# A change to a kernel

A Trainium2 kernel in raw Bass. Each change is traced through the code before it is run; then its result is given, and at the end why.

## The inputs

From the reference program:

~~~python
kernel_name = 'mk_xattn_ffn_d2_seqx_r8_2e4a65'
~~~

The reference program's inputs, by name, type and shape:

~~~text
x: float32 [16, 128, 128]
ctx_768: float32 [16, 128, 96]
L0_xattn_wq: float32 [128, 128]
L0_xattn_bq: float32 [128]
L0_xattn_wk: float32 [96, 128]
L0_xattn_bk: float32 [128]
L0_xattn_wv: float32 [96, 128]
L0_xattn_bv: float32 [128]
L0_xattn_wo: float32 [128, 128]
L0_xattn_bo: float32 [128]
L0_ffn_gate_w: float32 [8, 128]
L0_ffn_We: float32 [8, 128, 128]
L1_xattn_Wq: float32 [128, 1024]
L1_xattn_Wk: float32 [96, 1024]
L1_xattn_Wv: float32 [96, 1024]
L1_xattn_Wo: float32 [1024, 128]
L1_xattn_bo: float32 [128]
L1_xattn_q_down: float32 [128, 32]
L1_xattn_q_up: float32 [32, 1024]
L1_xattn_q_alpha: float32 [1]
L1_xattn_k_down: float32 [96, 32]
L1_xattn_k_up: float32 [32, 1024]
L1_xattn_k_alpha: float32 [1]
L1_xattn_v_down: float32 [96, 32]
L1_xattn_v_up: float32 [32, 1024]
L1_xattn_v_alpha: float32 [1]
L1_xattn_o_down: float32 [1024, 32]
L1_xattn_o_up: float32 [32, 128]
L1_xattn_o_alpha: float32 [1]
L1_xattn_Wk_ipa: float32 [96, 1024]
L1_xattn_Wv_ipa: float32 [96, 1024]
L1_ffn_router_w1: float32 [128, 128]
L1_ffn_router_w2: float32 [128, 16]
L1_ffn_w1: float32 [16, 128, 256]
L1_ffn_w2: float32 [16, 128, 256]
L1_ffn_w3: float32 [16, 256, 128]
~~~

## The kernel

This version passes the check below. Parts that the changes do not touch are left out, as marked.

~~~python
from contextlib import ExitStack
import concourse.bass as bass
from concourse import mybir
F32 = mybir.dt.float32
BF16 = mybir.dt.bfloat16
I32 = mybir.dt.int32
ALU = mybir.AluOpType
ACT = mybir.ActivationFunctionType
X = mybir.AxisListType.X
B, S, D = 16, 128, 128
C = 96
H = 16
D0 = D // H
D1 = 64
ID = H * D1
RANK = 32
IPA = 4
ORG = S - IPA
# ... lines 19 to 24 left out
NCH = H // CH
BANK = 512
def named(make, prefix, names):
    return type(prefix, (), {name: make(f"{prefix}_{name}") for name in names.split()})
def after(eng, sem, value):
    if not isinstance(value, int) or value >= 1:
        eng.wait_ge(sem, value)
def there(b):
    return not isinstance(b, int) or 0 <= b < B
# ... lines 34 to 49 left out
def build_program(nc, T, out):
    with ExitStack() as ctx:
        def sb(name, shape, dt=F32):
            return ctx.enter_context(nc.sbuf_tensor(name, shape, dt))
        def sem(name):
            return ctx.enter_context(nc.semaphore(name))
        bank = [ctx.enter_context(nc.psum_tensor(f"bank{n}", [128, BANK], F32)) for n in range(8)]
        MAXB = bank[0]
        SCB = bank[1:3]
        OB = bank[3:5]
        PB = bank[5:7]
        TB = bank[7]
        def blocks(b_, rows=128):
            return b_[0:rows, :].rearrange("p (g n) -> p g n", g=CH)
# ... lines 64 to 70 stand in the diff
        stats = sb("stats", [128, B, 6])
        mv = sb("mv", [128, B, 2])
        veps = sb("veps", [128, B])
        rstd = sb("rstd", [128, B, 1])
        class Arena:
            def __init__(self, name, size):
# ... lines 77 to 80 left out
            def take(self, shape, dt=F32):
                rows, dims = shape[0], shape[1:]
                n = 1
                for d in dims:
                    n *= d
                words = n if dt in (F32, I32) else n // 2
                assert self.at + words <= self.size, (self.at + words, self.size)
                flat = self.tile[0:rows, self.at:self.at + words]
                self.at += words
                if dt != F32:
                    flat = flat.bitcast(dt)
                letters = "abcde"[:len(dims)]
                return flat.rearrange(f"p ({' '.join(letters)}) -> p {' '.join(letters)}",
                                      **dict(zip(letters, dims)))
        early = Arena("early", 15872)
# ... lines 96 to 101 left out
        qT = sb("qT", [128, 2, 128])
        q_bf = sb("q_bf", [128, 2, 128], BF16)
        kT = wide.take([128, 2, H, S])
        x_bf = sb("x_bf", [128, 2, 128], BF16)
        k_bf = late.take([128, 2, H, 128], BF16)
        qm = early.take([128, 2, H, 128])
# ... lines 108 to 114 stand in the diff
        negmax = sb("negmax", [128, 128], BF16)
        negmaxT = sb("negmaxT", [128, 2, 128], BF16)
        pT = sb("pT", [128, 2, CH, 128])
        rsum = sb("rsum", [128, 2, H])
        o = wide.take([128, 2, ID])
        oT = wide.take([128, 2, 8, 128])
        attn1_slots = late.at
        wq0 = early.take([D, D])
        wk0 = early.take([C, D])
        bq0 = sb("bq0", [128, 1])
# ... lines 125 to 132 stand in the diff
        lower = sb("lower", [128, E0, E0])
        ys = early.take([128, 2, E0, D])
        ysum = sb("ysum", [128, 2, D])
        attn0_end, early.at = early.at, 0
        xn0 = early.take([128, B, D])
        xT0 = early.take([128, B, 128])
        lg = early.take([128, B, E0])
        beat = early.take([128, B, E0, E0])
        tie = early.take([128, B, E0, E0])
        nbeat = early.take([128, B, E0])
        top0 = early.take([128, B])
        ew = early.take([128, B, E0])
        wsum = early.take([128, B])
        ffn_w = early.take([128, B, E0])
        downT = early.take([RANK, 3 + 8, 128])
        ctx_ipaT = early.take([C, B * IPA])
        assert early.at <= attn0_slots
        early.at = attn0_end
        wq1 = late.take([D, ID])
        wk1 = late.take([C, ID])
# ... lines 153 to 166 stand in the diff
        up = late.take([RANK, 3, ID])
        up_o = late.take([RANK, D])
        ctx_ipa = late.take([B * IPA, C])
        assert late.at <= attn1_slots
        late.at = late_end
        wki, wvi = o[0:C, 0, :], o[0:C, 1, :]
# ... lines 173 to 175 left out
        early.again()
        rw1 = early.take([D, D])
        rw2 = early.take([D, E1])
        rw2_wide = early.take([D, 8 * (D + E1)])
        ew1 = early.take([D, 4, F1])
        ew2 = early.take([D, 4, F1])
        ew3 = early.take([128, 4, F1 // 128, D])
        count_i = early.take([128, 128], I32)
        count = early.take([128, 128])
        eo_all = early.take([128, B, EG, D])
        xn_all = early.take([128, B, D])
# ... lines 187 to 191 left out
        late.at = late_mark
# ... lines 193 to 198 left out
        ex_max = sb("ex_max", [128, 2, 1])
        ex_sum = sb("ex_sum", [128, 2, 1])
        top = sb("top", [128, 2, CAP])
        top_at = sb("top_at", [128, 2, CAP], mybir.dt.uint32)
        top_at_f = sb("top_at_f", [128, 2, CAP])
        slot_at = sb("slot_at", [128, B, EG])
# ... lines 205 to 211 stand in the diff
        A = named(sem, "a", "ctx_in xn tr xc_T qk qm km v q_sb k_sb v_sb q_bf k_bf smax maxed negT negT_sb "
                            "score exp pv rsum o oTr oT_sb proj x_new stats")
        F = named(sem, "f", "gate_tr gateT lower xn tr xT logit step ex slot y ys0 ys1 ysum x_new stats")
        W = named(sem, "w", "turned downT alpha zeros made taken out back")
        Z = named(sem, "z", "ctx_in xn tr xc_T x_bf k0 k1 k2 k3 v0 v1 k0_sb k1_sb k2_sb k3_sb v0_sb v1_sb k_bf "
                            "smax maxed negT negT_sb score exp pv rsum o oTr0 oTr1 oT_sb proj x_new stats "
                            "ipa_score ipa_step ipa_sub ipa_exp ipa_p ipa_turn ipa_pT")
        R = named(sem, "r", "wide count xn tr xT hid h logit step ex turned slot")
        G = named(sem, "g", "xn row turned oh got xg")
        X1 = named(sem, "x", "w0 w1 w2 w3 gv silu h eo eo_act eo_dve")
        w_in = (X1.w0, X1.w1, X1.w2, X1.w3)
        Y = named(sem, "y", "sum x_new stored")
        FOLDS = 19
        def fold_bank(s):
            return OB[s] if s < 2 else bank[(6, 7, 0, 5)[(s - 2) % 4]]
# ... lines 227 to 229 left out
        def act_exp(act, Z, keys, width, b, j):
            act.wait_ge(Z.score, b * NCH + j + 1)
            after(act, Z.pv, b * NCH + j - 1)
            act.activation(pT[0:keys, j % 2, :, :], blocks(SCB[j % 2], keys), ACT.Exp,
                           scale=float(width) ** -0.5).then_inc(Z.exp, 1)
        def dve_max(dve, Z, f, j, column, keys):
            dve.wait_ge(Z.smax, f * NCH + j + 1)
# ... lines 237 to 245 stand in the diff
        def dve_residual(dve, Z, t, add):
            dve.tensor_tensor(x_all[:, t, :], add, x_all[:, t, :], ALU.add).then_inc(Z.x_new, 1)
            dve.wait_ge(Z.x_new, t + 1)
        def dve_stats(dve, Z, t):
            dve.bn_stats(stats[:, t, :], x_all[:, t, :]).then_inc(Z.stats, 1)
        def pe_transpose_in(pe, Z, to, f, uf, freed):
            pe.wait_ge(Z.xn, f + 1)
            pe.wait_ge(Z.ctx_in, f + 1)
            after(pe, Z.v_sb, freed)
            pe.transpose(to[:, 0:128], xn[:, uf, :], ident[:, :])
            pe.transpose(to[0:C, 128:256], ctx_in[:, uf, :], ident[:, :]).then_inc(Z.tr, 1)
        def act_transposed_in(act, Z, of, f, uf):
            act.wait_ge(Z.tr, f + 1)
            act.activation(xT[:, uf, :], of[:, 0:128], ACT.Copy).then_inc(Z.xc_T, 1)
            act.activation(cT[:, uf, :], of[0:C, 128:256], ACT.Copy).then_inc(Z.xc_T, 1)
        def pool_ctx(pool, Z, b, u):
            after(pool, Z.tr, b - 1)
# ... lines 263 to 272 left out
        def eo_got(q, half, n):
            return bank[4 + 2 * (q % 2) + half][32 * n:32 * n + 32, 0:2 * D].rearrange("p (k d) -> p k d", k=2)
        def eo_rows(g, q, half, n):
            return eo_all[32 * q:32 * q + 32, :, :, :].rearrange("p (h k n) g d -> p h n g k d", h=2, k=2)[:, half, n, g, :, :]
        @block.sync
        def _(sp):
            def load(first, end, x_done, ctx_done):
                sp.dma_start(x_all[:, first:end, :], T["x"][first:end, :, :].rearrange("b s d -> s b d")).then_inc(x_done, 16)
                sp.dma_start(ctx_all[:, first:end, :], T["ctx_768"][first:end, :, :].rearrange("b s c -> s b c"))\
                    .then_inc(ctx_done, 16)
            load(0, 2, got.x0, got.ctx0)
            sp.dma_start(wq0[:, :], T["L0_xattn_wq"]).then_inc(got.attn0, 16)
            sp.dma_start(wk0[:, :], T["L0_xattn_wk"]).then_inc(got.attn0, 16)
            for bias, name in ((bq0, "L0_xattn_bq"), (bk0, "L0_xattn_bk")):
# ... lines 287 to 301 stand in the diff
            for n, (name, rows) in enumerate((("q", D), ("k", C), ("v", C))):
                sp.dma_start(down[0:rows, n, :], T[f"L1_xattn_{name}_down"]).then_inc(got.attn1, 16)
                sp.dma_start(up[:, n, :], T[f"L1_xattn_{name}_up"]).then_inc(got.attn1, 16)
            sp.dma_start(down_o[:, :, :], T["L1_xattn_o_down"].rearrange("(c p) r -> p c r", p=128)).then_inc(got.attn1, 16)
            sp.dma_start(up_o[:, :], T["L1_xattn_o_up"]).then_inc(got.attn1, 16)
            sp.dma_start(ctx_ipa[:, :], T["ctx_768"][:, ORG:S, :].rearrange("b j c -> b j c")).then_inc(got.attn1, 16)
            sp.dma_start(wki[:, :], T["L1_xattn_Wk_ipa"]).then_inc(got.attn1, 16)
            sp.dma_start(wvi[:, :], T["L1_xattn_Wv_ipa"]).then_inc(got.attn1, 16)
# ... lines 310 to 313 left out
            for c in range(8):
                sp.dma_start(ipa_v[8 * c:8 * c + 8, :, :], ipa_v_dram[:, :, c, :].rearrange("b r n -> r b n"))\
                    .then_inc(W.back, 16)
            engines_meet(sp, 2)
            sp.dma_start(rw1[:, :], T["L1_ffn_router_w1"]).then_inc(got.route, 16)
            sp.dma_start(rw2[:, :], T["L1_ffn_router_w2"]).then_inc(got.route, 16)
            def expert_weights(e, q):
                for slot, w in ((ew1, "L1_ffn_w1"), (ew2, "L1_ffn_w2")):
                    sp.dma_start(slot[:, q, :], T[w][e, :, :]).then_inc(w_in[q], 16)
                sp.dma_start(ew3[:, q, :, :], T["L1_ffn_w3"].rearrange("e (c p) n -> e p c n", p=128)[e, :, :, :])\
# ... lines 324 to 338 left out
        def _(pool):
            pool.memset(minus_half[:, :], -0.5).then_inc(made.consts, 1)
            pool.memset(ident[:, :], 0.0).then_inc(made.ident, 1)
            pool.memset(ident_bf[:, :], 0.0).then_inc(made.ident, 1)
            pool.wait_ge(made.ident, 2)
# ... lines 344 to 350 stand in the diff
                pool.affine_select(out=hmask[:, :], in_=hmask[:, :], compare_op=ALU.is_ge, fill=0.0, base=base,
                                   pattern=[[-D0 * way, H]], channel_multiplier=way).then_inc(made.hmask, 1)
            pool.memset(negmax[:, :], 0.0).then_inc(made.consts, 1)
            def rstds(n, first, end):
                pool.wait_ge(ln.veps, 2 * n - 1 if first == 0 else 2 * n)
# ... lines 356 to 361 left out
            pool.memset(pick[:, :, :], 0.0).then_inc(made.pick, 1)
            pool.wait_ge(made.pick, 1)
            pool.affine_select(out=pick[:, :, :], in_=pick[:, :, :], compare_op=ALU.not_equal, fill=1.0,
                               base=0, pattern=[[-1, H], [0, 128]], channel_multiplier=1).then_inc(made.pick, 1)
# ... lines 366 to 380 left out
            pool.wait_ge(W.made, 19)
# ... lines 382 to 385 left out
            def body(b, u):
                f, uf = b + 1, 1 - u
# ... lines 388 to 399 left out
            pool.tensor_copy(rw2_wide[:, :].rearrange("p (b n) -> p b n", b=8)[:, :, 0:E1],
                             rw2[:, :].unsqueeze(1).broadcast_to((D, 8, E1))).then_inc(R.wide, 1)
# ... lines 402 to 404 left out
            def body(b, u):
                pool.wait_ge(R.tr, 4)
                after(pool, G.got, b - 1)
                pool.tensor_copy(xn[:, u, :], xn_all[:, b, :]).then_inc(G.xn, 1)
            body(0, 0)
            body(1, 1)
            with pool.Fori(0, B // 2 - 1) as i:
                body(i * 2 + 2, 0)
                body(i * 2 + 3, 1)
            engines_meet(pool, 4)
# ... lines 415 to 420 stand in the diff
            def variances(stats_done, n, first, end):
                dve.wait_ge(stats_done, end)
                for b in range(first, end):
                    dve.bn_aggr(mv[:, b, :], stats[:, b, :]).then_inc(ln.mv, 1)
                dve.wait_ge(ln.mv, (n - 1) * B + end)
# ... lines 426 to 434 left out
            dve.wait_ge(got.attn0, 16 * 8)
            dve.wait_ge(made.consts, 2)
            dve.wait_ge(made.hmask, 3)
            def norm(t, ut):
                dve.wait_ge(A.pv, t * NCH + NCH)
# ... lines 440 to 446 stand in the diff
                if isinstance(b, int) and b == 0:
                    first_statistics(2, B, got.x)
                if there(t):
                    norm(t, uo)
                if there(f):
                    dve.wait_ge(A.q_sb, f + 1)
                    dve.tensor_tensor(qm[:, uo, :, :], qT[:, uo, :].unsqueeze(1).broadcast_to((128, H, 128)),
                                      hmask[:, :].unsqueeze(2).broadcast_to((128, H, 128)), ALU.mult)\
                        .then_inc(A.qm, 1)
                    dve.wait_ge(A.v, f + 1)
                    dve.tensor_tensor(vm[:, uo, :, :, 0:D0],
# ... lines 458 to 460 left out
                if there(t):
                    dve.wait_ge(A.proj, t + 1)
                    dve_residual(dve, A, t, TB[:, 0:D])
                if there(f):
                    dve_max(dve, A, f, 0, 0, S)
                if there(t):
                    dve_stats(dve, A, t)
# ... lines 468 to 474 stand in the diff
                    dve_xn(dve, A, b + 2, u)
            pipelined(dve, body, lambda: variances(A.stats, 2, 0, B - 2))
            variances(A.stats, 2, B - 2, B)
            engines_meet(dve, 1)
            dve.wait_ge(F.gate_tr, 1)
            dve.tensor_copy(gateT[:, :], TB[:, 0:E0]).then_inc(F.gateT, 1)
# ... lines 481 to 496 left out
            step(dve.tensor_tensor(ew[:, :, :], lg[:, :, :], top0[:, :].unsqueeze(2).broadcast_to(each), ALU.subtract))
            mine = lg[:, :, :].unsqueeze(3).broadcast_to(pairs)
            other = lg[:, :, :].unsqueeze(2).broadcast_to(pairs)
            step(dve.tensor_tensor(tie[:, :, :, :], other, mine, ALU.is_ge))
            step(dve.tensor_tensor(tie[:, :, :, :], tie[:, :, :, :], lower[:, :, :].unsqueeze(1).broadcast_to(pairs),
# ... lines 502 to 509 left out
            step(dve.tensor_tensor(ffn_w[:, :, :], ew[:, :, :], wsum[:, :].unsqueeze(2).broadcast_to(each), ALU.mult))
            def body(b, u):
                t, half = b - 1, E0 // 2
                if there(b):
                    dve.wait_ge(F.y, b + 1)
                    dve.tensor_tensor(ys[:, u, half:E0, :], blocks((SCB, OB)[u][1]),
                                      ffn_w[:, b, half:E0].unsqueeze(2).broadcast_to((128, half, D)), ALU.mult)\
# ... lines 517 to 540 left out
            def norm(b, u, j):
                dve.wait_ge(Z.pv, b * NCH + j + 1)
                got_o = OB[j % 2][:, 0:CH * (D1 + 1)].rearrange("p (h d) -> p h d", h=CH)
                sums = rsum[:, u, CH * j:CH * j + CH]
                dve.reciprocal(sums, got_o[:, :, D1]).then_inc(Z.rsum, 1)
                dve.wait_ge(Z.rsum, b * NCH + j + 1)
                dve.tensor_tensor(o[:, u, CH * D1 * j:CH * D1 * (j + 1)].rearrange("p (h d) -> p h d", h=CH),
                                  got_o[:, :, 0:D1], sums.unsqueeze(2).broadcast_to((128, CH, D1)), ALU.mult)\
                    .then_inc(Z.o, 1)
            def ipa_scores(f, uf):
                dve.wait_ge(Z.ipa_score, f + 1)
                sc = TB[:, 0:H * IPA].rearrange("p (h j) -> p h j", h=H)
                dve.tensor_reduce(ipa_max[:, uf, :], sc, X, ALU.max).then_inc(Z.ipa_step, 1)
                dve.wait_ge(Z.ipa_step, f * 3 + 1)
                dve.tensor_tensor(ipa_s[:, uf, :, :], sc, ipa_max[:, uf, :].unsqueeze(2).broadcast_to((128, H, IPA)),
                                  ALU.subtract).then_inc(Z.ipa_sub, 1)
            def ipa_norm(f, uf):
                dve.wait_ge(Z.ipa_exp, f + 1)
                dve.tensor_reduce(ipa_sum[:, uf, :], ipa_s[:, uf, :, :], X, ALU.add).then_inc(Z.ipa_step, 1)
                dve.wait_ge(Z.ipa_step, f * 3 + 2)
                dve.reciprocal(ipa_sum[:, uf, :], ipa_sum[:, uf, :]).then_inc(Z.ipa_step, 1)
                dve.wait_ge(Z.ipa_step, f * 3 + 3)
                dve.tensor_tensor(ipa_s[:, uf, :, :], ipa_s[:, uf, :, :],
                                  ipa_sum[:, uf, :].unsqueeze(2).broadcast_to((128, H, IPA)), ALU.mult)\
                    .then_inc(Z.ipa_p, 1)
            def body(b, u):
                f, t, uo = b + 1, b - 1, 1 - u
                if there(t):
                    norm(t, uo, 3)
# ... lines 570 to 573 left out
                if there(b):
                    norm(b, u, 0)
# ... lines 576 to 579 left out
                if there(t):
                    dve.wait_ge(Z.proj, t + 1)
                    dve_residual(dve, Z, t, TB[:, 0:D])
# ... lines 583 to 587 left out
                    dve.wait_ge(Z.v0, f + 1)
                    dve.tensor_copy(v1[0:ORG, uo, 0:8, 0:D1], PB[0][0:ORG, :].rearrange("p (h d) -> p h d", h=8))\
                        .then_inc(Z.v0_sb, 1)
                if there(b):
                    norm(b, u, 1)
                if there(f):
# ... lines 594 to 605 stand in the diff
            variances(Z.stats, 4, B - 2, B)
            engines_meet(dve, 3)
            for b in range(B):
                if b in (0, B - 2):
                    dve.wait_ge(ln.rstd, 7 if b == 0 else 8)
                dve.tensor_scalar(xn_all[:, b, :], x_all[:, b, :], mv[:, b, 0:1], rstd[:, b, :],
                                  ALU.subtract, ALU.mult).then_inc(R.xn, 1)
            steps = 0
            def ready():
                nonlocal steps
                after(dve, R.step, steps - 1)
# ... lines 617 to 658 left out
            for t in range(2):
                dve.wait_ge(R.turned, t + 1)
                for n, to in enumerate((slot_at, slot_w)):
                    dve.tensor_copy(to[:, 8 * t:8 * t + 8, :],
# ... lines 663 to 666 left out
            def body(b, u):
                after(dve, G.turned, b - 1)
# ... lines 669 to 701 left out
        def _(act):
            act.preload_act_table(ACT.Exp)
            act.wait_ge(got.attn0, 16 * 8)
            act.wait_ge(made.hmask, 3)
            def body(b, u):
                f, uf = b + 1, 1 - u
                if there(f):
                    act_transposed_in(act, A, PB[1], f, uf)
                if there(b):
                    act_exp(act, A, S, D0, b, 0)
                if there(f):
                    act.wait_ge(A.qk, f + 1)
                    act.activation(qT[:, uf, :], PB[0][:, 0:128], ACT.Identity, bias=bq0[:, :])\
                        .then_inc(A.q_sb, 1)
                    act.activation(q_bf[:, uf, :], PB[0][:, 0:128], ACT.Identity, bias=bq0[:, :])\
                        .then_inc(A.q_bf, 1)
                    act.activation(kT[:, uf, 0, :], PB[0][:, 128:256], ACT.Identity, bias=bk0[:, :])\
                        .then_inc(A.k_sb, 1)
                    act.wait_ge(A.k_sb, f + 1)
                    for h in range(H):
                        if h == 8 and there(b):
                            act_exp(act, A, S, D0, b, 1)
                        ins = act.activation(km_bf[:, uf, h, :], kT[:, uf, 0, :], ACT.Copy, scale=hmask[:, h:h + 1])
# ... lines 725 to 733 left out
            act.wait_ge(got.attn1, 16 * 20)
# ... lines 735 to 743 left out
            def take(s):
                act.wait_ge(W.made, s + 1)
                got_w = fold_bank(s)
                if s < 2:
                    to, got_w = wq1T[:, 4 * s:4 * s + 4, :], blocks(got_w)
                elif s < 4:
                    to = wk1T[:, 4 * (s - 2):4 * (s - 2) + 4, :]
                    got_w = got_w[:, 0:4 * C].rearrange("p (c k) -> p c k", c=4)
                elif s < 6:
                    to, got_w = wv1[:, 512 * (s - 4):512 * (s - 4) + 512], got_w[0:C, :]
                elif s < 8:
                    to, got_w = wo1[:, 4 * (s - 6):4 * (s - 6) + 4, :], blocks(got_w)
                elif s < 12:
                    n = s - 8
                    to = mT[:, :, :].rearrange("c (n g t) d -> c n t g d", n=2, t=2)[:, n // 2, n % 2, :, :]
                    got_w = blocks(got_w, C)
                elif s == 12:
                    to, got_w = ctx_ipaT[:, :], got_w[0:C, 0:B * IPA]
                elif s < 15:
                    if s == 13:
                        act.wait_ge(W.zeros, 2)
                    to, got_w = (ipa_kT, ipa_vT)[s - 13], got_w[:, :].rearrange("p (c b j) -> p c b j", c=8, b=B)
                    act.activation(to[0:64, :, :, 0, :], got_w[0:64, :, :, :], ACT.Copy)
                    to, got_w = to[64:128, :, :, 1, :], got_w[64:128, :, :, :]
                elif s < 17:
                    n = s - 15
                    to = ipa_k[:, :, 32 * n:32 * n + 32].rearrange("p b (c r) -> p c b r", c=4)
                    got_w = got_w[:, :].rearrange("p (c b r) -> p c b r", c=4, b=B)
                else:
                    to, got_w = ipa_v_rows[:, 4 * (s - 17):4 * (s - 17) + 4, :], blocks(got_w)
                act.activation(to, got_w, ACT.Copy).then_inc(W.taken, 1)
            take(0)
            take(1)
            for n in range(4):
                act.wait_ge(F.tr, n + 1)
                act.activation(xT0[:, 4 * n:4 * n + 4, :], blocks((TB, MAXB)[n % 2]), ACT.Copy).then_inc(F.xT, 1)
# ... lines 780 to 785 left out
            for b in range(B):
                act.wait_ge(F.y, b + 1)
                after(act, F.ysum, b - 1)
                for e in range(E0 // 2):
                    act.activation(ys[:, b % 2, e, :], blocks((SCB, OB)[b % 2][0])[:, e, :], ACT.Copy,
# ... lines 791 to 794 left out
            def body(b, u):
                f, t, uo = b + 1, b - 1, 1 - u
                if there(f):
                    act_transposed_in(act, Z, TB, f, uo)
# ... lines 799 to 802 left out
                if there(t):
                    for half, done in enumerate((Z.oTr0, Z.oTr1)):
                        act.wait_ge(done, t + 1)
                        act.activation(oT[:, uo, 4 * half:4 * half + 4, :], blocks(PB[half]), ACT.Copy)\
# ... lines 807 to 809 left out
                if there(f):
# ... lines 811 to 813 left out
                    for n, (done, copied, other) in enumerate(((Z.k1, Z.k1_sb, Z.k0_sb), (Z.k3, Z.k3_sb, Z.k2_sb))):
# ... lines 815 to 819 left out
                        after(act, Z.smax, (f - 1) * NCH)
# ... lines 821 to 841 left out
            def body(b, u):
                t = b - 1
                if there(b):
                    act.wait_ge(G.turned, b + 1)
                    after(act, G.got, b - 1)
# ... lines 847 to 859 left out
            def silus(e, g, q):
                for c in range(2):
                    act.wait_ge(X1.gv, 2 * e + c + 1)
                    after(act, X1.h, 2 * e + c - 1)
# ... lines 864 to 868 left out
                for n in range(4):
                    ins = act.activation(eo_rows(g, q, 0, n), eo_got(q, 0, n), ACT.Copy)
                ins.then_inc(X1.eo_act, 1)
            act.drain().then_inc(X1.eo_act, 2)
            experts(act, silus, body)
# ... lines 874 to 880 stand in the diff
                after(pe, A.maxed, f * NCH + j)
                pe.matmul(blocks(MAXB), q_bf[:, uf, :], km_bf[:, uf, CH * j:CH * j + CH, :],
                          start=True, stop=True).then_inc(A.smax, 1)
            def scores(b, u, j):
                if isinstance(b, int) and b == 0:
                    pe.wait_ge(made.pick, 2)
                if j == 0:
                    pe.wait_ge(A.negT_sb, b + 1)
                    pe.wait_ge(A.qm, b + 1)
                    pe.wait_ge(A.k_sb, b + 1)
                after(pe, A.exp, b * NCH + j - 1)
                for g in range(CH):
                    h = CH * j + g
                    to = blocks(SCB[j % 2])[:, g, :]
                    pe.matmul(to, pick[0:H, h, :], negmaxT[0:H, u, :], start=True, stop=False)
                    mm = pe.matmul(to, kT[:, u, 0, :], qm[:, u, h, :], start=False, stop=True)
                mm.then_inc(A.score, 1)
            def values(b, u, j):
                pe.wait_ge(A.exp, b * NCH + j + 1)
                if isinstance(b, int) and b == 0:
                    pe.wait_ge(made.vm, 2)
                if j == 0:
                    pe.wait_ge(A.v_sb, b + 1)
                    after(pe, A.o, b - 1)
                half = j // 2
                for g in range(CH):
                    h = CH * (j % 2) + g
                    own = vm[:, u, half, :, :].rearrange("p h c -> p (h c)")[:, 128 * h:128 * h + 128]
                    mm = pe.matmul(OB[u][:, half * 128:half * 128 + 128], own, pT[:, j % 2, g, :],
                                   start=(h == 0), stop=(h == 7))
                mm.then_inc(A.pv, 1)
            def body(b, u):
# ... lines 913 to 917 left out
                if there(f):
                    pe.wait_ge(A.xc_T, 2 * f + 2)
                    after(pe, A.km, f * NCH)
                    pe.matmul(PB[0][:, 0:128], wq0[:, :], xT[:, uo, :], start=True, stop=True)
                    pe.matmul(PB[0][:, 128:256], wk0[:, :], cT[:, uo, :], start=True, stop=True).then_inc(A.qk, 1)
                    pe.matmul(PB[1][:, 0:D], cT[:, uo, :], wv0[:, :], start=True, stop=True).then_inc(A.v, 1)
                if there(b):
                    scores(b, u, 1)
                if there(t):
# ... lines 927 to 935 stand in the diff
                    maxima(f, uo, 0)
                if there(b):
                    scores(b, u, 2)
                if there(f):
                    maxima(f, uo, 1)
                if there(b):
                    values(b, u, 1)
# ... lines 943 to 948 left out
                if there(b):
                    values(b, u, 2)
                if there(f):
                    after(pe, A.x_new, f - 1)
                    pe.wait_ge(A.maxed, f * NCH + NCH)
                    pe.matmul(TB[0:H, 0:128], negmax[:, 0:H], ident_bf[:, :], start=True, stop=True)\
                        .then_inc(A.negT, 1)
                if there(b):
                    values(b, u, 3)
# ... lines 958 to 960 left out
            pe.transpose(TB[:, 0:E0], gate_in[:, :], ident[0:E0, 0:E0]).then_inc(F.gate_tr, 1)
            pe.wait_ge(got.attn1, 16 * 20)
            for n, rows in enumerate((D, C, C)):
                mm = pe.transpose(PB[0][0:RANK, 128 * n:128 * n + rows], down[0:rows, n, :], ident[0:rows, 0:rows])
            mm.then_inc(W.turned, 1)
            for n in range(2):
                for c in range(4):
                    mm = pe.transpose(blocks(SCB[n], RANK)[:, c, :], down_o[:, 4 * n + c, :], ident[:, :])
                mm.then_inc(W.turned, 1)
            def turned_weights(n, w, part, rows, to):
                for c in range(4):
                    block_c = slice(128 * (4 * n + c), 128 * (4 * n + c) + 128)
                    pe.matmul(to[:, rows * c:rows * c + rows], w[:, block_c], ident[0:rows, 0:rows], start=True, stop=False)
                    mm = pe.matmul(to[:, rows * c:rows * c + rows], up[:, part, block_c], downT[:, part, 0:rows],
                                   start=False, stop=True)
                return mm
            def fold(s):
                to = fold_bank(s)
                if s >= 6:
                    pe.wait_ge(W.taken, s - 3)
                if s < 2:
                    mm = turned_weights(s, wq1, 0, D, to)
                elif s < 4:
                    mm = turned_weights(s - 2, wk1, 1, C, to)
                elif s < 6:
                    part = slice(512 * (s - 4), 512 * (s - 4) + 512)
                    pe.matmul(to[0:C, :], ident[0:C, 0:C], wv1[:, part], start=True, stop=False)
                    mm = pe.matmul(to[0:C, :], downT[:, 2, 0:C], up[:, 2, part], start=False, stop=True)
                elif s < 8:
                    for c in range(4):
                        n = 4 * (s - 6) + c
                        pe.matmul(blocks(to)[:, c, :], ident[:, :], wo1[:, n, :], start=True, stop=False)
                        mm = pe.matmul(blocks(to)[:, c, :], downT[:, 3 + n, :], up_o[:, :], start=False, stop=True)
                elif s < 12:
                    n = s - 8
                    rows = slice(D1 * (n % 2), D1 * (n % 2) + D1)
                    for g in range(CH):
                        c = CH * (n // 2) + g
                        mm = pe.matmul(blocks(to, C)[:, g, :], wk1T[rows, c, :], wq1T[rows, c, :], start=True, stop=True)
                elif s == 12:
                    mm = pe.transpose(to[0:C, 0:B * IPA], ctx_ipa[:, :], ident[0:B * IPA, 0:B * IPA])
                elif s < 15:
                    pe.wait_ge(W.taken, 13)
                    for c in range(8):
                        mm = pe.matmul(to[:, 64 * c:64 * c + 64], (wki, wvi)[s - 13][:, 128 * c:128 * c + 128],
                                       ctx_ipaT[:, :], start=True, stop=True)
                elif s < 17:
                    pe.wait_ge(W.taken, 14)
                    for c in range(4):
                        n = 4 * (s - 15) + c
                        mm = pe.matmul(blocks(to)[:, c, :], wq1T[:, n, :], ipa_kT[:, n, :, :, :], start=True, stop=True)
                else:
                    pe.wait_ge(W.taken, 15)
                    for c in range(4):
                        n = 4 * (s - 17) + c
                        mm = pe.matmul(blocks(to)[:, c, :], ipa_vT[:, n, :, :, :], wo1[:, n, :], start=True, stop=True)
                mm.then_inc(W.made, 1)
# ... lines 1018 to 1026 left out
            for n in range(4):
                pe.wait_ge(F.xn, 4 * n + 4)
                after(pe, F.xT, n - 1)
                for k in range(4):
                    mm = pe.transpose(blocks((TB, MAXB)[n % 2])[:, k, :], xn0[:, 4 * n + k, :], ident[:, :])
# ... lines 1032 to 1040 left out
            for b in range(B):
# ... lines 1042 to 1044 left out
                for half in range(2):
                    mm = pe.matmul(blocks((SCB, OB)[b % 2][half]), xT0[:, b, :], we[:, 4 * half:4 * half + 4, :],
# ... lines 1047 to 1051 left out
            def maxima(f, uf, j):
# ... lines 1053 to 1055 left out
                after(pe, Z.maxed, f * NCH + j)
                pe.matmul(blocks(MAXB)[:, :, 0:ORG], x_bf[:, uf, :], k_bf[:, uf, CH * j:CH * j + CH, 0:ORG],
                          start=True, stop=True).then_inc(Z.smax, 1)
            def scores(b, u, j):
                if j == 0:
                    for s in (Z.negT_sb, Z.k0_sb, Z.k1_sb, Z.k2_sb, Z.k3_sb):
                        pe.wait_ge(s, b + 1)
                after(pe, Z.exp, b * NCH + j - 1)
                for g in range(CH):
                    h = CH * j + g
                    to = blocks(SCB[j % 2], ORG)[:, g, :]
                    pe.matmul(to, pick[0:H, h, 0:ORG], negmaxT[0:H, u, :], start=True, stop=False)
                    mm = pe.matmul(to, kT[:, u, h, 0:ORG], xT[:, u, :], start=False, stop=True)
                mm.then_inc(Z.score, 1)
            def values(b, u, j):
                pe.wait_ge(Z.exp, b * NCH + j + 1)
                if j == 0:
                    pe.wait_ge(Z.v0_sb, b + 1)
                    pe.wait_ge(Z.v1_sb, b + 1)
                after(pe, Z.o, b * NCH + j - 1)
                for g in range(CH):
                    mm = pe.matmul(OB[j % 2][:, (D1 + 1) * g:(D1 + 1) * (g + 1)], pT[0:ORG, j % 2, g, :],
                                   v1[0:ORG, u, CH * j + g, :], start=True, stop=True)
                mm.then_inc(Z.pv, 1)
            def keys(n, uf, f, done, freed_by):
                after(pe, *freed_by)
                for g in range(CH):
                    mm = pe.matmul(blocks(PB[n % 2])[:, g, 0:ORG], mT[:, CH * n + g, :], cT[:, uf, 0:ORG],
                                   start=True, stop=True)
                mm.then_inc(done, 1)
            def body(b, u):
                f, t, uo = b + 1, b - 1, 1 - u
# ... lines 1088 to 1094 stand in the diff
                    scores(b, u, 0)
                if there(t):
                    pe.wait_ge(Z.o, t * NCH + NCH)
                    pe.wait_ge(Z.v0_sb, t + 2) if there(b) else None
                    pe.wait_ge(Z.v1_sb, t + 2) if there(b) else None
                    for half, done in enumerate((Z.oTr0, Z.oTr1)):
                        for c in range(4):
                            n = 4 * half + c
                            mm = pe.transpose(blocks(PB[half])[:, c, :], o[:, uo, 128 * n:128 * n + 128], ident[:, :])
# ... lines 1104 to 1106 left out
                if there(f):
                    pe.wait_ge(Z.xc_T, 2 * f + 2)
                    pe.matmul(TB[:, 0:H * IPA], xT[:, uo, :], ipa_k[:, f, :], start=True, stop=True)\
# ... lines 1110 to 1114 left out
                if there(b):
                    values(b, u, 0)
                if there(f):
                    keys(2, uo, f, Z.k2, (Z.k0_sb, f + 1))
                    keys(3, uo, f, Z.k3, (Z.k1_sb, f + 1))
                if there(t):
                    pe.wait_ge(Z.oT_sb, 2 * t + 2)
                    if there(f):
                        pe.wait_ge(Z.ipa_sub, f + 1)
                    for c in range(8):
# ... lines 1125 to 1132 stand in the diff
                    maxima(f, uo, 0)
                    for n, (done, freed) in enumerate(((Z.v0, Z.k2_sb), (Z.v1, Z.k3_sb))):
                        pe.wait_ge(freed, f + 1)
                        pe.matmul(PB[n][0:ORG, :], cT[:, uo, 0:ORG], wv1[:, 512 * n:512 * n + 512],
                                  start=True, stop=True).then_inc(done, 1)
                if there(b):
                    values(b, u, 1)
                if there(f):
                    maxima(f, uo, 1)
                if there(b):
                    scores(b, u, 3)
                if there(f):
                    maxima(f, uo, 2)
                    after(pe, Z.x_new, f - 1)
# ... lines 1147 to 1161 stand in the diff
            def turn(n):
                pe.wait_ge(R.xn, 4 * n + 4)
                after(pe, R.xT, n - 1)
                for k in range(4):
                    mm = pe.transpose(blocks(bank[n % 2])[:, k, :], xn_all[:, 4 * n + k, :], ident[:, :])
                mm.then_inc(R.tr, 1)
            turn(0)
            for n in range(4):
# ... lines 1170 to 1172 left out
                after(pe, R.h, n - 1)
# ... lines 1174 to 1181 left out
            ident4 = ident[:, :].rearrange("p (b g q) -> p q b g", b=8, g=EG)
# ... lines 1183 to 1189 left out
            def body(b, u):
                t = b - 1
                if there(b):
                    pe.wait_ge(G.row, b + 1)
                    after(pe, G.oh, b - 1)
                    for g in range(EG):
                        mm = pe.matmul(blocks(bank[u])[:, g, :], oh_bf[:, u, g, :], ident_bf[:, :],
                                       start=True, stop=True)
                    mm.then_inc(G.turned, 1)
                if there(t):
                    pe.wait_ge(G.oh, t + 1)
                    pe.wait_ge(G.xn, t + 1)
                    after(pe, G.xg, t - 1)
# ... lines 1203 to 1211 left out
            def inner(e, g, q):
                pe.wait_ge(w_in[q % 4], 48 * (g + q // 4 + 1))
                for c in range(2):
                    after(pe, X1.h, 2 * e + c - 1)
# ... lines 1216 to 1233 left out
            for b in range(B):
                after(pe, Y.x_new, b - 1)
# ... lines 1236 to 1253 left out
~~~

## The check

Each version is built for the chip and then run in the instruction-level simulator with its race detector on. The run must end, and the outputs must be finite and agree with the reference within bounds. A version can fail by a data race, a semaphore race, a deadlock, NaN or inf, wrong values, a read of memory that it has not written, or a refusal by the build. The simulator fills memory that was never written with NaN and refuses most reads of bytes that still belong to an earlier tile.

## Change 1, to the kernel above

~~~diff
--- before.py
+++ after.py
@@ -64,7 +64,6 @@
         ident = sb("ident", [128, 128])
         ident_bf = sb("ident_bf", [128, 128], BF16)
         pick = sb("pick", [H, H, 128], BF16)
-        ones_row = sb("ones_row", [1, 128])
         minus_half = sb("minus_half", [128, B])
         x_all = sb("x_all", [128, B, D])
         ctx_all = sb("ctx_all", [128, B, C])
@@ -108,7 +107,7 @@
         km_bf = early.take([128, 2, H, 128], BF16)
         vm = early.take([128, 2, 2, 8, 136])
         attn0_slots = early.at
-        o0T = sb("o0T", [64, 2, 2, 128])
+        o0T = sb("o0T", [64 + 1, 2, 2, 128])
         rsum0 = sb("rsum0", [64, 2, 2, 128])
         hmask = sb("hmask", [128, H])
         v1 = late.take([128, 2, H, D1 + 1])
@@ -125,8 +124,7 @@
         bk0 = sb("bk0", [128, 1])
         wv0 = early.take([C, D])
         bv0 = early.take([128, D])
-        wo0 = early.take([64, 2, D])
-        bo0 = sb("bo0", [1, D])
+        wo0 = early.take([64 + 1, 2, D])
         gate_in = sb("gate_in", [E0, D])
         gateT = early.take([D, E0])
         we = early.take([D, E0, D])
@@ -153,14 +151,13 @@
         mT = late.take([C, H, D])
         wv1 = late.take([C, ID])
         wo1 = late.take([128, 8, D])
-        bo1 = sb("bo1", [1, D])
         alpha = sb("alpha", [128, 4])
         ipa_k = late.take([D, B, H * IPA])
-        ipa_v = sb("ipa_v", [H * IPA, B, D])
+        ipa_v = sb("ipa_v", [H * IPA + 1, B, D])
         ipa_s = sb("ipa_s", [128, 2, H, IPA])
         ipa_max = sb("ipa_max", [128, 2, H])
         ipa_sum = sb("ipa_sum", [128, 2, H])
-        ipa_pT = sb("ipa_pT", [H * IPA, 2, 128])
+        ipa_pT = sb("ipa_pT", [H * IPA + 1, 2, 128])
         late_end, late.at = late.at, 0
         down = late.take([128, 3, RANK])
         down_o = late.take([128, 8, RANK])
@@ -205,7 +202,7 @@
         slot_w = sb("slot_w", [128, B, EG])
         ipa_v_dram = nc.dram_tensor("ipa_v_scratch", (B, 2 * IPA, 8, D), F32, kind="Internal").ap()
         block = ctx.enter_context(nc.Block())
-        made = named(sem, "made", "consts ident pick hmask vm")
+        made = named(sem, "made", "consts ident pick hmask vm ones")
         got = named(sem, "got", "x0 x ctx0 ctx attn0 ffn0 attn1 ipa route stored")
         ln = named(sem, "ln", "stats mv veps rstd")
         phase_end = sem("phase_end")
@@ -237,9 +234,9 @@
             after(dve, Z.negT, f)
             dve.tensor_reduce(negmax[:, column:column + CH], blocks(MAXB)[:, :, 0:keys], X, ALU.max,
                               negate=True).then_inc(Z.maxed, 1)
-        def dve_negmaxT(dve, Z, f, uf, width):
+        def dve_negmaxT(dve, Z, f, uf, to):
             dve.wait_ge(Z.negT, f + 1)
-            dve.tensor_copy(negmaxT[0:width, uf, :], TB[0:width, 0:128]).then_inc(Z.negT_sb, 1)
+            dve.tensor_copy(negmaxT[0:H, uf, :], to[0:H, 0:128]).then_inc(Z.negT_sb, 1)
         def dve_xn(dve, Z, b, u):
             dve.tensor_scalar(xn[:, u, :], x_all[:, b, :], mv[:, b, 0:1], rstd[:, b, :],
                               ALU.subtract, ALU.mult).then_inc(Z.xn, 1)
@@ -287,15 +284,16 @@
                 sp.dma_start(bias[:, :], T[name].rearrange("(p a) -> p a", a=1)).then_inc(got.attn0, 16)
             sp.dma_start(wv0[:, :], T["L0_xattn_wv"]).then_inc(got.attn0, 16)
             sp.dma_start(bv0[:, :], T["L0_xattn_bv"].rearrange("(a n) -> a n", a=1).broadcast_to((128, D))).then_inc(got.attn0, 16)
-            sp.dma_start(wo0[:, :, :], T["L0_xattn_wo"].rearrange("(a p) n -> p a n", a=2)).then_inc(got.attn0, 16)
-            sp.dma_start(bo0[:, :], T["L0_xattn_bo"].rearrange("(a n) -> a n", a=1)).then_inc(got.attn0, 16)
+            sp.dma_start(wo0[0:64, :, :], T["L0_xattn_wo"].rearrange("(a p) n -> p a n", a=2)).then_inc(got.attn0, 16)
+            sp.dma_start(wo0[64:65, 1, :], T["L0_xattn_bo"].rearrange("(a n) -> a n", a=1)).then_inc(got.attn0, 16)
             load(2, B, got.x, got.ctx)
             sp.dma_start(gate_in[:, :], T["L0_ffn_gate_w"]).then_inc(got.ffn0, 16)
             sp.dma_start(we[:, :, :], T["L0_ffn_We"].rearrange("e d m -> d e m")).then_inc(got.ffn0, 16)
             for w, name in ((wq1, "Wq"), (wk1, "Wk"), (wv1, "Wv")):
                 sp.dma_start(w[:, :], T["L1_xattn_" + name]).then_inc(got.attn1, 16)
             sp.dma_start(wo1[:, :, :], T["L1_xattn_Wo"].rearrange("(c p) n -> p c n", p=128)).then_inc(got.attn1, 16)
-            sp.dma_start(bo1[:, :], T["L1_xattn_bo"].rearrange("(a n) -> a n", a=1)).then_inc(got.attn1, 16)
+            sp.dma_start(ipa_v[H * IPA:H * IPA + 1, :, :], T["L1_xattn_bo"].rearrange("(a b n) -> a b n", a=1, b=1)
+                         .broadcast_to((1, B, D))).then_inc(got.attn1, 16)
             for n, name in enumerate("qkvo"):
                 sp.dma_start(alpha[:, n:n + 1], T[f"L1_xattn_{name}_alpha"].rearrange("(a n) -> a n", a=1)
                              .broadcast_to((128, 1))).then_inc(got.attn1, 16)
@@ -344,7 +342,6 @@
             for m in (ident, ident_bf):
                 pool.affine_select(out=m[:, :], in_=m[:, :], compare_op=ALU.not_equal, fill=1.0, base=0,
                                    pattern=[[-1, 128]], channel_multiplier=1).then_inc(made.ident, 1)
-            pool.memset(ones_row[:, :], 1.0).then_inc(made.ident, 1)
             pool.memset(hmask[:, :], 1.0).then_inc(made.hmask, 1)
             for base, way in ((0, 1), (D0 - 1, -1)):
                 pool.wait_ge(made.hmask, 1 if way == 1 else 2)
@@ -415,6 +412,8 @@
             engines_meet(pool, 5)
         @block.vector
         def _(dve):
+            for ones in (o0T[64:65, :, :, :], ipa_pT[H * IPA:H * IPA + 1, :, :]):
+                dve.memset(ones, 1.0).then_inc(made.ones, 1)
             dve.memset(vm[:, :, :, :, :], 0.0).then_inc(made.vm, 1)
             dve.wait_ge(made.vm, 1)
             dve.memset(vm[:, :, :, :, 64:64 + D0], 1.0).then_inc(made.vm, 1)
@@ -440,7 +439,7 @@
                 dve.reciprocal(rsum0[:, ut, :, :], OB[ut][64:128, 0:256].rearrange("p (a n) -> p a n", a=2))\
                     .then_inc(A.rsum, 1)
                 dve.wait_ge(A.rsum, t + 1)
-                dve.tensor_tensor(o0T[:, ut, :, :], OB[ut][0:64, 0:256].rearrange("p (a n) -> p a n", a=2),
+                dve.tensor_tensor(o0T[0:64, ut, :, :], OB[ut][0:64, 0:256].rearrange("p (a n) -> p a n", a=2),
                                   rsum0[:, ut, :, :], ALU.mult).then_inc(A.o, 1)
             def body(b, u):
                 f, t, uo = b + 1, b - 1, 1 - u
@@ -468,7 +467,7 @@
                 if there(f):
                     for j in range(1, NCH):
                         dve_max(dve, A, f, j, CH * j, S)
-                    dve_negmaxT(dve, A, f, uo, H)
+                    dve_negmaxT(dve, A, f, uo, TB)
                 if isinstance(b, int) and b == 0:
                     dve.wait_ge(ln.rstd, 2)
                 if there(b + 2):
@@ -594,12 +593,12 @@
                     dve_max(dve, Z, f, 1, CH, ORG)
                     dve_max(dve, Z, f, 2, 2 * CH, ORG)
                     dve.wait_ge(Z.ipa_turn, f + 1)
-                    dve.tensor_copy(ipa_pT[:, uo, :], TB[0:H * IPA, 0:128]).then_inc(Z.ipa_pT, 1)
+                    dve.tensor_copy(ipa_pT[0:H * IPA, uo, :], TB[0:H * IPA, 0:128]).then_inc(Z.ipa_pT, 1)
+                if there(b):
+                    norm(b, u, 2)
+                if there(f):
                     dve_max(dve, Z, f, 3, 3 * CH, ORG)
-                if there(b):
-                    norm(b, u, 2)
-                if there(f):
-                    dve_negmaxT(dve, Z, f, uo, H)
+                    dve_negmaxT(dve, Z, f, uo, MAXB)
                 if there(b + 2):
                     dve_xn(dve, Z, b + 2, u)
             pipelined(dve, body, lambda: variances(Z.stats, 4, 0, B - 2))
@@ -874,7 +873,8 @@
             engines_meet(act, 5)
         @block.tensor
         def _(pe):
-            pe.wait_ge(made.ident, 5)
+            pe.wait_ge(made.ident, 4)
+            pe.wait_ge(made.ones, 2)
             pe.wait_ge(got.attn0, 16 * 8)
             def maxima(f, uf, j):
                 pe.wait_ge(A.km, f * NCH + j + 1)
@@ -927,9 +927,8 @@
                     pe.wait_ge(A.o, t + 1)
                     if there(f):
                         after(pe, A.negT_sb, f)
-                    for half in range(2):
-                        pe.matmul(TB[:, 0:D], o0T[:, uo, half, :], wo0[:, half, :], start=(half == 0), stop=False)
-                    pe.matmul(TB[:, 0:D], ones_row[:, :], bo0[:, :], start=False, stop=True).then_inc(A.proj, 1)
+                    pe.matmul(TB[:, 0:D], o0T[0:64, uo, 0, :], wo0[0:64, 0, :], start=True, stop=False)
+                    pe.matmul(TB[:, 0:D], o0T[:, uo, 1, :], wo0[:, 1, :], start=False, stop=True).then_inc(A.proj, 1)
                 if there(b):
                     values(b, u, 0)
                 if there(f):
@@ -1088,7 +1087,7 @@
                 if there(f):
                     pe.wait_ge(Z.xn, f + 1)
                     pe.wait_ge(Z.ctx_in, f + 1)
-                    after(pe, Z.negT_sb, f)
+                    after(pe, Z.ipa_pT, f)
                     pe.transpose(TB[:, 0:128], xn[:, uo, :], ident[:, :])
                     pe.transpose(TB[0:C, 128:256], ctx_in[:, uo, :], ident[:, :]).then_inc(Z.tr, 1)
                 if there(b):
@@ -1125,8 +1124,7 @@
                         pe.matmul(TB[:, 0:D], oT[:, uo, c, :], wo1[:, c, :], start=(c == 0), stop=False)
                     if isinstance(t, int) and t == 0:
                         pe.wait_ge(W.back, 16 * 8)
-                    pe.matmul(TB[:, 0:D], ipa_pT[:, uo, :], ipa_v[:, t, :], start=False, stop=False)
-                    pe.matmul(TB[:, 0:D], ones_row[:, :], bo1[:, :], start=False, stop=True).then_inc(Z.proj, 1)
+                    pe.matmul(TB[:, 0:D], ipa_pT[:, uo, :], ipa_v[:, t, :], start=False, stop=True).then_inc(Z.proj, 1)
                 if there(b):
                     scores(b, u, 2)
                 if there(f):
@@ -1147,15 +1145,15 @@
                     pe.wait_ge(Z.ipa_p, f + 1)
                     pe.matmul(TB[0:H * IPA, 0:128], ipa_s[:, uo, :, :].rearrange("p h j -> p (h j)"), ident[:, :],
                               start=True, stop=True).then_inc(Z.ipa_turn, 1)
+                if there(b):
+                    values(b, u, 2)
+                if there(f):
                     maxima(f, uo, 3)
                 if there(b):
-                    values(b, u, 2)
+                    values(b, u, 3)
                 if there(f):
                     pe.wait_ge(Z.maxed, f * NCH + NCH)
-                    pe.wait_ge(Z.ipa_pT, f + 1)
-                    pe.matmul(TB[0:H, 0:128], negmax[:, 0:H], ident_bf[:, :], start=True, stop=True).then_inc(Z.negT, 1)
-                if there(b):
-                    values(b, u, 3)
+                    pe.matmul(MAXB[0:H, 0:128], negmax[:, 0:H], ident_bf[:, :], start=True, stop=True).then_inc(Z.negT, 1)
             pipelined(pe, body)
             engines_meet(pe, 3)
             pe.wait_ge(R.wide, 2)
~~~

### Trace

1. The diff in order.
   - `ones_row` goes.
   - `o0T` grows from 64 to 65 partitions.
   - `wo0` grows to 65 and `bo0` goes.
   - `bo1` goes; `ipa_v` and `ipa_pT` grow from 64 to 65 partitions.
   - `made` gains `ones`.
   - `dve_negmaxT` takes a source bank instead of a width.
   - Sync: `bo0` loads into `wo0[64:65, 1, :]`, and `bo1` into row 64 of `ipa_v` with a broadcast over B.
   - Pool: the `ones_row` memset and its `made.ident` increment go.
   - Vector: two memsets of row 64, increments of `made.ones`; `o0T[0:64]` in `norm`; the A call passes `TB`; in phase Z `norm(b, u, 2)` moves before `dve_max` 3, and negmaxT is read from `MAXB`.
   - Tensor: waits `made.ident` 4 and `made.ones` 2; the bias matmuls are folded into K=65 matmuls; the Z transposes wait on `Z.ipa_pT`; `values` 2 and 3 move, and negT goes to `MAXB`.

2. Initial counts. `made.ident` gets two memsets and two `affine_select`s, so 4 in the printed lines, and PE waits 4. `made.ones` gets 2 from one engine, and PE waits 2. Could a left-out line still wait for 5 or use `ones_row`? The printed lines show no such use, and the rest cannot be seen.

3. New memsets. `o0T[64:65, ...]` and `ipa_pT[64:65, ...]` are fp32 SBUF, one partition starting at 64, a quadrant boundary, on the vector engine. Later writes are `o0T[0:64, ut]` and `ipa_pT[0:64, uo]`, so row 64 keeps 1.0 in both slots. PE waits `made.ones` 2 before any use.

4. Bias of attention 0. Are all 65 rows written? The first matmul reads `wo0[0:64, 0, :]` only. The second reads `wo0[:, 1, :]`: rows 0 to 63 from the `wo` load, row 64 from the `bo0` load. Row 64 of half 0 stays unwritten and unread. `got.attn0` counts wq0, wk0, bq0, bk0, wv0, bv0, wo0, bo: 8 loads, 128, as the waits say. Both operands start at partition 0 with 65 rows; output `TB[:, 0:128]` is one bank, start on the first matmul and not on the second. The sum is both halves plus 1.0 times bo. The arena's word count does not depend on rows, so no space moves. Closed.

5. Bias of attention 1. The source is (1,1,128) broadcast to (1,16,128); the destination `ipa_v[64:65, :, :]` is (1,16,128). `W.back` loads fill rows 8c to 8c+7 for c up to 7, rows 0 to 63, so the two do not overlap. `got.attn1`: 3 + 1 + 1 + 4 + 6 + 2 + 1 + 2 = 20, and PE waits 16*20. `ipa_v[:, t, :]` then holds bo1 in row 64 for each t. The group in TB starts at c=0 and stops at the ipa matmul, which increments `Z.proj`. Closed.

6. negT into `MAXB`. Is DVE still reading bank 0 when PE writes it? PE waits `Z.maxed >= f*NCH + NCH`, so all four reductions of f have finished. The output is `MAXB[0:16, 0:128]`, start true; it clears bits only on quadrant 0 of that bank, by the Trainium skill's page PSUM — Partial Sum Buffer, and no group is open there: each `maxima` matmul is start and stop in one.

7. The next write to `MAXB`. `maxima(f+1, 0)` waits printed `Z.maxed, (f+1)*NCH`, which is met before DVE copies negT. Can it overwrite or collide with that copy? Body b=f runs `scores(b, u, 0)` first, which waits `Z.negT_sb >= b + 1` = f+1, the increment on that copy. With f=0: body -1 makes negT, body 0 waits `negT_sb` 1 in `scores`, then runs `maxima(1, 0)`. Trip 7 waits 8 before `maxima(8, 0)`. The last: f=15, and body 15 waits 16; no further maxima follow. Closed by that wait.

8. TB under the new wait. In body b its uses run: transposes of f; ACT copies (`Z.xc_T, 2 * f + 2`); ipa scores; DVE to `Z.ipa_sub`; projection of t; residual, `after(pe, Z.x_new, f - 1)`; ipa turn; DVE copy with `Z.ipa_pT`. The next transposes wait `Z.ipa_pT, f`, the count after the copy of f-1. At f=0 the wait vanishes, with no earlier copy in this phase; at f=8 it is 8; at f=15 it is 15. Closed for bodies with f.

9. The bodies with no f. In body 15 the projection of t=14 overwrites TB, last read by the `ipa_pT` copy of 15; PE has explicitly waited only `ipa_pT` 15, enough for its operand of 14 but not for that 16th copy. Does something else order it? `scores(15, u, 0)` waits `negT_sb` 16. That increment belongs to a DVE instruction behind the 16th copy, after `norm(b, u, 2)` and `dve_max` 3. The page on the tensor engine states that DVE is strict FIFO; the vector page's warning concerns a same-engine read after write with no semaphore. Here a later instruction's own semaphore reaches PE, and DVE has also waited on `Z.rsum` between. In body 16, the projection of t=15 reads `ipa_pT` of 15, covered by the same `negT_sb` 16. Its TB write follows `Z.o, t * NCH + NCH`, whose `norm(15, 3)` stands behind the residual of 14 on DVE. Closed, through DVE order rather than a direct wait.

10. Buffer reuse. `ipa_pT[uo]` for f is rewritten after `ipa_turn` f, which PE issues after the projection of t=f-2 on the same slot. `negmaxT[uf]` for f is rewritten after negT f, behind the scores of f-2 on PE. MATMULs complete in program order. Closed.

11. Deadlock from the new order. PE tail: turn, values 2, maxima 3, values 3, wait `maxed`, negT. DVE tail: max 1, max 2, `ipa_pT` copy, norm 2, max 3, negmaxT.
    - values 2 needs `Z.o` b*4+1 (norm 0) and exp b*4+3; neither stands behind the copy.
    - norm 2 needs `pv` b*4+3, from values 2, before maxima 3.
    - maxima 3 needs `maxed` f*4+3, from max 2, earlier on DVE.
    - values 3 needs `Z.o` b*4+2 (norm 1) and exp 4; that exp needs score 4, issued before maxima 2, and `pv` b*4+2.
    - negT needs max 3, which needs maxima 3 and norm 2, both ahead.
    
    For b=-1 only the f parts remain and for b=15 only values and norms; both drain. ACT's left-out lines cannot be followed; the printed ACT waits name nothing made after negT. No cycle found.

12. Phase A still turns negmax into `TB` and passes `TB`, with H rows copied as before. Consistent.

13. Weighing. Every new row has a writer and a wait before its first read, counts agree, and the riskiest new access, negT in `MAXB` against the next `maxima`, is closed by `pe.wait_ge(s, b + 1)` over `Z.negT_sb` in `scores`. The residual doubt is the indirect order of the last `ipa_pT` copy and the left-out lines. The forecast is a pass.

Verdict before the run: it passes the check (chance of passing: 88 in 100).

### Result

The version passed the check.

## Why change 1 passed

A near version failed with a data race:

~~~text
RaceCondition: Serialization hazard (Pool instruction with Q7 core 4 writing SBUF partitions 64-79 then Pool instruction with Q7 core 0 writing SBUF partitions 64-79): the earlier instruction is Pool instruction #10 and engine Pool is only synchronized with Pool instructions through #7 when the current instruction issues; two Q7 cores both reading, or both writing, the same 16 SBUF partitions at the same time can corrupt data and hang the Pool engine (seen on trn2 hardware). Make the Pool engine wait for the earlier instruction's completion before it issues the current one.
Earlier instruction:
[cut]
~~~

From that version to this one:

~~~diff
--- before.py
+++ after.py
@@ -203,5 +203,5 @@
         ipa_v_dram = nc.dram_tensor("ipa_v_scratch", (B, 2 * IPA, 8, D), F32, kind="Internal").ap()
         block = ctx.enter_context(nc.Block())
-        made = named(sem, "made", "consts ident pick hmask vm")
+        made = named(sem, "made", "consts ident pick hmask vm ones")
         got = named(sem, "got", "x0 x ctx0 ctx attn0 ffn0 attn1 ipa route stored")
         ln = named(sem, "ln", "stats mv veps rstd")
@@ -343,6 +343,4 @@
                 pool.affine_select(out=m[:, :], in_=m[:, :], compare_op=ALU.not_equal, fill=1.0, base=0,
                                    pattern=[[-1, 128]], channel_multiplier=1).then_inc(made.ident, 1)
-            for ones in (o0T[64:65, :, :, :], ipa_pT[H * IPA:H * IPA + 1, :, :]):
-                pool.memset(ones, 1.0).then_inc(made.ident, 1)
             pool.memset(hmask[:, :], 1.0).then_inc(made.hmask, 1)
             for base, way in ((0, 1), (D0 - 1, -1)):
@@ -415,4 +413,6 @@
         @block.vector
         def _(dve):
+            for ones in (o0T[64:65, :, :, :], ipa_pT[H * IPA:H * IPA + 1, :, :]):
+                dve.memset(ones, 1.0).then_inc(made.ones, 1)
             dve.memset(vm[:, :, :, :, :], 0.0).then_inc(made.vm, 1)
             dve.wait_ge(made.vm, 1)
@@ -874,5 +874,6 @@
         @block.tensor
         def _(pe):
-            pe.wait_ge(made.ident, 6)
+            pe.wait_ge(made.ident, 4)
+            pe.wait_ge(made.ones, 2)
             pe.wait_ge(got.attn0, 16 * 8)
             def maxima(f, uf, j):
~~~

The place that could break most easily is the setting of row 64 to 1.0 in `o0T` and `ipa_pT`. In the near version Pool did it with `pool.memset(ones, 1.0)` right after the `affine_select` calls on `ident` and `ident_bf`, with no wait between. The rule comes from the message: two Q7 cores writing the same 16 partitions must be ordered, by a wait or an explicit drain. A memset that starts at partition 64 has its core 0 there, while an instruction over 128 partitions from 0 serves partitions 64-79 with core 4. The message names those two cores; the earlier instruction, Pool #10, is likely an `affine_select`, since its text is cut. Pool was synchronized only through #7. The GPSIMD page agrees that successive Pool instructions are no barrier between cores.

Here `dve.memset(ones, 1.0).then_inc(made.ones, 1)` runs on the vector engine, so no Q7 core touches those rows at that point. `pe.wait_ge(made.ones, 2)` and `pe.wait_ge(made.ident, 4)` cover the first reads. Later writes stop at row 63: `o0T[0:64, ...]`, `ipa_pT[0:H * IPA, ...]`.

The kernel before the change had `pool.memset(ones_row[:, :], 1.0)`, whose tile starts at partition 0, so its core numbering matched that of its neighbours. The message calls the hazard real on trn2; neither version was run on a chip.

The trace in hindsight. The forecast was right. Step 3 decided the point the near run exposes: it puts both row memsets on the vector engine at partition 64, with PE waiting for 2. It closes on the quadrant boundary and the wait, and does not test what Pool would do at that start. The trace ranks negT in `MAXB` as riskiest; steps 6 and 7 close that. The counts recompute: 4 for `made.ident`, 8 loads for `got.attn0`, 20 for `got.attn1`. The pass settles, for the simulator, step 9's indirect order of the last `ipa_pT` copy and step 11's order of waits. Steps 2 and 11 rested partly on left-out lines.

To carry over. When a constant moves from a tile at partition 0 to a row at partition 64, check which engine writes it: on Pool, compare the Q7 core numbering with that of unwaited neighbours, since it counts from the operand's start partition.
